# A change to a kernel

A Trainium2 kernel in raw Bass. Each change is traced through the code before it is run; then its result is given, and at the end why.

## The inputs

From the reference program:

~~~python
kernel_name = 'mk_cond_resid_d4_seqx_r8_71c83c'
~~~

The reference program's inputs, by name, type and shape:

~~~text
x: float32 [128, 32, 256]
itok_B_1_198: int32 [128]
itok_Bx257_0_4111: int32 [128, 257]
itok_B_37_3939: int32 [128]
itok_B_0_7: int32 [128]
itok_B_0_6: int32 [128]
L0_cond_weights: float32 [200, 32, 32]
L1_cond_Wq: float32 [256, 256]
L1_cond_Wk: float32 [128, 256]
L1_cond_Wv: float32 [128, 256]
L1_cond_Wo: float32 [256, 256]
L1_cond_q_norm_scale: float32 [32]
L1_cond_k_norm_scale: float32 [32]
L1_cond_k_blocks: float32 [4112, 4, 16, 32]
L1_cond_v_blocks: float32 [4112, 4, 16, 32]
L2_cond_weights: float32 [8, 32, 32]
L3_cond_W: float32 [256, 256]
L3_cond_A: float32 [8, 16, 256]
L3_cond_Bm: float32 [8, 256, 16]
L3_cond_scalings: float32 [8]
~~~

## The kernel

This version passes the check below. Parts that the changes do not touch are left out, as marked.

~~~python
import math
from contextlib import ExitStack
import concourse.bass as bass
from concourse import mybir
def cond_resid_kernel(
    nc, x, cond, table, kvlen, subj, adapt, w0, wq, wk, wv, wo, qscale, kscale, k_blocks, v_blocks, w2, w3, a3, b3, s3, out
):
    f32, bf16, i32 = mybir.dt.float32, mybir.dt.bfloat16, mybir.dt.int32
    ALU = mybir.AluOpType
    ACT = mybir.ActivationFunctionType
    AX = mybir.AxisListType
    B, C, T = x.shape
    NBLK = table.shape[1]
    POOL_BLOCKS, G, BLOCK, HD = k_blocks.shape
    H = wq.shape[0] // HD
    HPG = H // G
    KVD = G * HD
    WINDOW = 128
    W = 11
    WP = 12
    KEYS = W * BLOCK
    GB = 8
    ROWS = GB * W
    NG = B // GB
    TB = 128 // C
    NT = B // TB
    NS = (C + BLOCK - 2) // BLOCK + 1
    NW = NS * B
    HB = BLOCK // 2
    HK = HB * W
# ... lines 31 to 38 left out
    out_t = out.rearrange("(n b) c t -> n (b c) t", b=TB)
    k_old = k_blocks.rearrange("n g o d -> n (g o d)")
    v_old = v_blocks.rearrange("n g o d -> n (g o d)")
    q_d = nc.dram_tensor("q_spill", [NT, 128, T], f32, kind="Internal").ap()
    v_d = nc.dram_tensor("values_by_group", [NG, ROWS * BLOCK, KVD], f32, kind="Internal").ap()
    x1_d = nc.dram_tensor("x1_spill", [NT, 128, T], f32, kind="Internal").ap()
    w0_d = nc.dram_tensor("w0_picked", [B, C * C], f32, kind="Internal").ap()
    w2_d = nc.dram_tensor("w2_picked", [B, C * C], f32, kind="Internal").ap()
    new_d = nc.dram_tensor("written_blocks", [NW * BLOCK, 2 * KVD], f32, kind="Internal").ap()
    new_blocks = new_d.rearrange("(n o) c -> n (o c)", o=BLOCK)
    new_rows = new_d.rearrange("(s b o) c -> s b (o c)", b=B, o=BLOCK)
    ctx = ExitStack()
    with ctx:
        def sb(name, shape, dt=f32):
            return ctx.enter_context(nc.sbuf_tensor(name, shape, dt))
# ... lines 54 to 68 stand in the diff
        wnat = room[:, 0:20 * 128].rearrange("p (i d) -> p i d", i=20)
        same = room[:, 20 * 128:20 * 128 + NS * NW].rearrange("p (s w) -> p s w", s=NS)
        later_at = 20 * 128 + NS * NW
        later_or_same = room[:, later_at:later_at + (2 * NS - 1) * 128].rearrange("p (s b) -> p s b", b=128)
        pick_at = later_at + (2 * NS - 1) * 128
        wpick = [room[:, pick_at:pick_at + C * C], proom[:, 0:C * C]]
        kv = room[:, vg_at:vg_at + 8 * 2 * KVD].rearrange("p (u c) -> p u c", u=8)
        x1s = [vroom[:, T * u:T * u + T] for u in range(4)]
        q1s = [vroom[:, T * u:T * u + T] for u in range(4, 8)]
        xT = [troom[:, T * i:T * i + T].rearrange("p (c t) -> p c t", c=2) for i in range(2)]
# ... lines 79 to 83 left out
        x3T = [eroom[:, T * i:T * i + T].rearrange("p (c t) -> p c t", c=2) for i in (4, 5)]
        oT = [eroom[:, T * i:T * i + T].rearrange("p (h f t) -> p h f t", h=HPG, f=TB) for i in (6, 7)]
# ... lines 86 to 88 left out
        ident = sb("ident", [128, 128])
        ones = sb("ones", [128, 128])
        iota_i = sb("iota_i", [128, NW], i32)
        iota = sb("iota", [128, NW])
        key_i = sb("key_i", [128, KEYS], i32)
# ... lines 94 to 101 left out
        mask_sel = sb("mask_sel", [128, 2, 128], bf16)
# ... lines 103 to 150 left out
        stab = sb("stab", [128, 2, NT, HD])
        wkvT = sb("wkvT", [128, 2, 2 * KVD])
        wqT = sb("wqT", [128, 2, T])
        woT = sb("woT", [128, HPG, T])
        w3T = sb("w3T", [128, 2, T])
        abT = sb("abT", [128, 2, T])
        bd = sb("bd", [128, NT, 128])
        old = [sb(f"old{i}", [128, 2, G * BLOCK * HD]) for i in range(2)]
        new = [sb(f"new{i}", [128, BLOCK, 2, KVD]) for i in range(2)]
        xin = [sb(f"xin{i}", [128, T]) for i in range(4)]
        kv_idx = sb("kv_idx", [128, 8], i32)
        rp = sb("rp", [128, 5, T])
        rms = sb("rms", [128, 2, 3, H])
        qr = [sb(f"qr{i}", [128, T]) for i in range(2)]
# ... lines 165 to 176 stand in the diff
        NORM_AT = TB * HPG * C
        s_len, s_tab, s_cond, s_subj, s_adapt = (sem(n) for n in ("len_in", "table_in", "cond_in", "subj_in", "adapt_in"))
        s_gain, s_scal = sem("gain_in"), sem("scal_in")
        s_wk, s_wq, s_wo, s_w3, s_ab = (sem(n) for n in ("wkv_in", "wq_in", "wo_in", "w3_in", "ab_in"))
        s_pick = [sem("w0_picked_in"), sem("w2_picked_in")]
        s_pickw = [sem("w0_picked_out"), sem("w2_picked_out")]
        s_bd = [sem("bd0_in"), sem("bd2_in")]
        s_xin = [sem(f"x_in{i}") for i in range(4)]
        s_q = [sem(f"q_in{i}") for i in range(2)]
        s_vst = [sem(f"values_out{i}") for i in range(2)]
        s_vin = [sem(f"values_in{i}") for i in range(2)]
        s_spill = [sem(f"x1_out{i}") for i in range(4)]
        s_x1 = [sem(f"x1_in{i}") for i in range(4)]
        s_bg = [sem(f"base_in{i}") for i in range(4)]
        s_bs = [sem(f"base_out{i}") for i in range(2)]
        s_scat = [sem(f"tokens_out{i}") for i in range(8)]
        s_gold = [sem(f"old_in{i}") for i in range(2)]
        s_gnew = [sem(f"new_in{i}") for i in range(2)]
        s_out = [sem(f"out_done{i}") for i in range(2)]
        s_cchain = sem("constant_made")
        s_dset = sem("setup_op")
        s_wrow, s_later, s_places, s_relay, s_reads = (sem(n) for n in ("wrow_ps", "later_ps", "positions_ps", "relay_ps", "reads_ps"))
        s_wt, s_wtc, s_trig, s_perm, s_w3i = (sem(n) for n in ("weights_turned", "weights_copied", "trig_ready", "base_permuted", "w3_plus_i"))
        s_zero, s_zfill, s_crow = sem("old_zeroed"), sem("second_blocks_zeroed"), sem("crow_ps")
        s_order = [sem(f"old_reordered{i}") for i in range(2)]
        s_gix = [sem("old_index_staged"), sem("new_index_staged")]
        s_look, s_passed, s_sp_passed = sem("slot_looked_up"), sem("pool_passed"), sem("sync_passed")
        s_l0, s_xtc, s_tr1, s_kvp, s_kvc, s_qc, s_x1c = (
            sem(n) for n in ("l0_done", "x1T_copied", "x1_turned", "kvq_projected", "kv_copied", "q_copied", "x1_copied"))
        s_kr, s_ms, s_rstd, s_rope = (sem(n) for n in ("k_roped", "ms_ready", "rstd_ready", "rope_op"))
        s_tix = sem("token_index_staged")
        s_qk, s_max, s_exp, s_rec, s_rrep, s_pt, s_ptc, s_pv = (
# ... lines 209 to 226 stand in the diff
            return [(kind, n)] if 0 <= n < NT else []
        def prep_steps(k):
            grp, table = k // 8 + 1, PREP if k >= 0 else FIRST_PREP
            if not 0 <= grp < NG:
                return []
            return [(kind, grp if u is None else 2 * grp + u) for kind, u in table.get(k % 8, [])]
        def rotated_tiles(k):
            grp = k // 8 + 1
            return [2 * grp + ROTATE[k % 8]] if 1 <= grp < NG and k % 8 in ROTATE else []
# ... lines 236 to 249 stand in the diff
        def rope_of_pair(pair):
            return pair + {12: 1}.get(pair, 2) if isinstance(pair, int) and pair >= 12 else pair
        def rope_of_tile(tile):
            return 12 + 2 * tile if isinstance(tile, int) and tile < 2 else NT // 2 + tile
        def misc(step, it):
            bank, before = place[step]
            return bank, before + PER_LOOP[bank] * it
        def await_bank(eng, step, it):
            bank, before = misc(step, it)
            if not isinstance(before, int) or before > 0:
                eng.wait_ge(s_empty[bank], before)
        def await_step(eng, step, it):
            bank, before = misc(step, it)
            eng.wait_ge(s_full[bank], before + 1)
        def await_copied(eng, step, it):
            bank, before = misc(step, it)
            eng.wait_ge(s_empty[bank], before + 1)
        def await_keys(eng, grp, it):
            last = {place[(f"k{i}", grp)][0]: (f"k{i}", grp) for i in range(4)}
            for step in last.values():
                await_copied(eng, step, it)
        def reordered_piece(i, which, piece):
            at = slice(4 * piece, 4 * piece + 4)
            return (new[i][0:ROWS, at, which, :].rearrange("p o (g d) -> p g o d", g=G),
                    old[i][0:ROWS, which, :].rearrange("p (g o d) -> p g o d", g=G, o=BLOCK)[:, :, at, :])
        def pieces_in_slot(k, by_slot):
            if k in (0, 1):
                return 0, (2 * k, 2 * k + 1)
            kk = k + EARLY
            if k < 6 or kk // 8 + 2 >= NG:
                return 0, ()
            return kk // 8 % 2, by_slot.get(k % 8, ())
        def await_refill(eng, k, it):
            kk = max(k, 0) + EARLY
            i, fills = kk // 8 % 2, it + kk // 16 + 1
            eng.wait_ge(s_gold[i], 32 * fills + 32)
            await_keys(eng, kk // 8, it)
            eng.wait_ge(s_vst[i], 16 * fills)
# ... lines 288 to 296 left out
        def _(dve):
# ... lines 298 to 337 left out
            for j, unused in enumerate((pick[:, :], hjunk[:, 0:NBLK], crow[:, 0:NBLK])):
                put(v.scalar_tensor_tensor(unused, iota[:, 0:NBLK], slots[:, j:j + 1], tab[:, :], ALU.is_equal, ALU.mult,
                                           accum_out=blk[:, j:j + 1]))
# ... lines 341 to 429 left out
            for s, unused in enumerate((hjunk[:, :], ctab[:, 0, 0:NW // HD, :].rearrange("p n d -> p (n d)"),
                                        stab[:, 0, 0:NW // HD, :].rearrange("p n d -> p (n d)"))):
                put(v.scalar_tensor_tensor(unused, wrow[:, :], blk[:, s:s + 1], crow[:, :], ALU.is_equal, ALU.mult,
                                           accum_out=own[:, s:s + 1]))
# ... lines 434 to 442 left out
            for i, bit in enumerate((3, 2, 1, 0)):
                width -= 2 ** bit
                at = tok[:, 0, 0:C] if bit == 0 else moved[:, i % 2, 0:width]
# ... lines 446 to 498 left out
            def scale_by_rstd(dst, dst_sem, index, i):
# ... lines 500 to 503 left out
                v.tensor_tensor(dst, rp[:, 3 + i, :].rearrange("p (a h d) -> p a h d", a=outer, d=HD), per_head, ALU.mult).then_inc(dst_sem, 1)
            def look_up_half(it, h):
                at = bass.ds(6 * it + h // 2, 1)
# ... lines 507 to 509 left out
                if h % 2 == 0:
                    v.scalar_tensor_tensor(pick[:, :], iota[:, 0:NBLK], slots[:, at_blk], tab[:, :], ALU.is_equal, ALU.mult,
                                           accum_out=blk[:, at_blk]).then_inc(s_look, 1)
                else:
                    v.scalar_tensor_tensor(hjunk[:, :], wrow[:, :], blk[:, at_blk], crow[:, :], ALU.is_equal, ALU.mult,
                                           accum_out=hits[:, at]).then_inc(s_look, 1)
# ... lines 516 to 526 left out
            def rotate_queries(it, n, parts):
                at = 4 * it + n
# ... lines 529 to 584 left out
            for i in range(2):
                dve.wait_ge(s_gold[i], 32)
                for piece in range(4):
                    v.tensor_copy(*reordered_piece(i, 0, piece)).then_inc(s_order[i], 1)
                if i == 0:
                    scale_keys(3, 3)
            def make_pen(n, n0):
                v.tensor_scalar(pen_hi[:, :], keypos[:, :], tok_hi[:, bass.ds(n, 1)], None, ALU.is_gt).then_inc(s_pen1, 1)
                dve.wait_ge(s_pen1, n + 1)
                v.scalar_tensor_tensor(pen[n0 % 2][:, :], keypos[:, :], tok_lo[:, bass.ds(n, 1)], pen_hi[:, :],
                                       ALU.is_le, ALU.add).then_inc(s_pen, 1)
            def slot(it, k):
# ... lines 597 to 628 stand in the diff
                    rotate_queries(it, n, (1,))
# ... lines 630 to 635 stand in the diff
                for piece in pieces:
                    if piece == 0:
                        await_refill(dve, k, it)
                    v.tensor_copy(*reordered_piece(i, 0, piece)).then_inc(s_order[i], 1)
                for kind, n in fin_step(k):
                    bank, _ = misc((kind, n), it)
                    if kind == "x2":
                        dve.wait_ge(s_x1[n % 4], 16 * (it + n // 4) + 16)
                        await_step(dve, (kind, n), it)
                        v.tensor_tensor(x2s[n % 2][:, :], ps_m[bank][:, 0:T], xin[n % 4][:, :], ALU.add).then_inc(s_empty[bank], 1)
                    if kind == "xa":
                        await_step(dve, (kind, n), it)
                        v.tensor_tensor(xam[n % 2][:, :].rearrange("p (f t) -> p f t", f=TB),
                                        ps_m[bank][:, 0:128].rearrange("p (f t) -> p f t", f=TB),
                                        amask[:, bass.ds(16 * it + 4 * n, TB)].unsqueeze(2).broadcast_to([128, TB, C]),
                                        ALU.mult).then_inc(s_empty[bank], 1)
            run_slots(dve, slot)
        @block.gpsimd
        def _(pool):
            made = [0]
            def make(ins):
                made[0] += 1
                ins.then_inc(s_cchain, 1)
# ... lines 659 to 665 left out
            make(pool.affine_select(out=ident[:, :], in_=ident[:, :], compare_op=ALU.not_equal, fill=1.0, base=0,
                                    pattern=[[-1, 128]], channel_multiplier=1))
            assert made[0] == cmark_iota
            for i, (s_idx, idx, w) in enumerate(((s_cond, cond_i, w0), (s_subj, subj_i, w2))):
# ... lines 670 to 673 left out
                if i == 0:
                    make(pool.memset(ones[:, :], 1.0))
                    assert made[0] == cmark_ones
                    make(pool.memset(bd[:, :, :], 0.0))
                    make(pool.memset(later_or_same[:, :, :], 1.0))
                    assert made[0] == cmark_bd + 1
            settled()
            make(pool.affine_select(out=later_or_same[:, 0:NS - 1, :], in_=later_or_same[:, 0:NS - 1, :], compare_op=ALU.is_ge,
                                    fill=0.0, base=0, pattern=[[0, NS - 1], [-1, 128]], channel_multiplier=1))
            make(pool.affine_select(out=later_or_same[:, NS - 1:, :], in_=later_or_same[:, NS - 1:, :], compare_op=ALU.is_gt,
                                    fill=0.0, base=0, pattern=[[0, NS], [-1, 128]], channel_multiplier=1))
            assert made[0] == cmark_masks
            make(pool.memset(mask_sel[:, :, :], 0.0))
# ... lines 687 to 693 stand in the diff
                                    pattern=[[-C, TB], [0, HPG], [-1, C]], channel_multiplier=1))
            assert made[0] == cmark_all
            pool.wait_ge(s_dset, mark["base"])
            pool.wait_ge(s_zero, 2)
            pool.wait_ge(s_zfill, 16)
            pool.wait_ge(s_pickw[0], 16)
            for i in range(2):
# ... lines 701 to 705 left out
            for r in range(2):
                at = wnat[:, 12 + 3 * r, :]
                pool.tensor_tensor(out=at, in0=at, in1=ident[:, :], op=ALU.add).then_inc(s_w3i, 1)
            def past_waits():
                pool.sem_inc(s_passed, 1)
# ... lines 711 to 713 left out
            def pair(it, p, following):
                tile0, u0, index = 8 * it + 2 * p, 2 * p, 4 * it + p
                for u in (u0, u0 + 1):
                    if not isinstance(it, int) or it > 0:
                        pool.wait_ge(s_scat[u], 16 * it)
                    past_waits()
# ... lines 720 to 727 left out
                past_waits()
                for u in (u0, u0 + 1):
                    pool.indirect_dma_start(out=new_d, out_offset=bass.IndirectOffsetOnAxis(ap=kv_idx[:, u:u + 1], axis=0),
                                            in_=kv[:, u, :], in_offset=None,
                                            bounds_check=NW * BLOCK - 1, oob_is_err=False).then_inc(s_scat[u], 16)
            def stage_index(i, j, g2):
                past_waits()
                pool.tensor_copy(g_idx[0:ROWS, 2 * i + j:2 * i + j + 1], rd_idx[0:ROWS, j, bass.ds(g2, 1)]).then_inc(s_gix[j], 1)
            def gather_old(i, g2):
                stage_index(i, 0, g2)
                pool.wait_ge(s_gix[0], g2 + 1)
                past_waits()
# ... lines 740 to 743 left out
            def gather_new(i, g2, reordered):
                stage_index(i, 1, g2)
                pool.wait_ge(s_gix[1], g2 + 1)
                pool.wait_ge(s_order[i], reordered)
                past_waits()
# ... lines 749 to 766 left out
            pool.wait_ge(s_order[0], 8)
            gather_old(0, 2)
            for u in range(8):
                pool.wait_ge(s_scat[u], 16 * (NT // 8))
            for i in range(2):
                gather_new(i, i, 8)
            def slot(it, k):
# ... lines 774 to 779 stand in the diff
                    gather_old(1 - i, 2 * it + grp + 1)
                if j == 4 and k > 0 and grp < NG:
                    fills = it + kk // 16 + 1
                    pool.wait_ge(s_gnew[i], 16 * fills)
                    gather_new(i, 2 * it + grp, 8 * fills + 8)
            run_slots(pool, slot)
        @block.sync
        def _(sp):
# ... lines 788 to 797 left out
            for i, wd in enumerate((w0_d, w2_d)):
                sp.wait_ge(s_dset, mark[f"w{i}"])
                sp.dma_start(wd, wpick[i][:, :]).then_inc(s_pickw[i], 16)
                if i == 0:
                    sp.wait_ge(s_pickw[0], 16)
                    for f in range(TB):
                        sp.dma_start(bd[C * f:C * f + C, :, C * f:C * f + C],
                                     w0_d.rearrange("(n f) (c d) -> f c n d", f=TB, d=C)[f]).then_inc(s_bd[0], 16)
            def past_waits():
                sp.sem_inc(s_sp_passed, 1)
            def load_and_spill(n, u, load):
# ... lines 809 to 814 left out
                past_waits()
# ... lines 816 to 837 left out
            for f in range(TB):
                sp.dma_start(bd[C * f:C * f + C, :, C * f:C * f + C],
                             w2_d.rearrange("(n f) (c d) -> f c n d", f=TB, d=C)[f]).then_inc(s_bd[1], 16)
            def slot(it, k):
                grp = k // 8 + 1
                for n in rotated_tiles(k - 2):
                    if n + 2 < NT:
                        sp.wait_ge(s_rope, ROPE * rope_of_tile(4 * it + n) + ROPE)
                        past_waits()
                        sp.dma_start(qs[n % 2][:, :], q_d[4 * it + n + 2, :, :]).then_inc(s_q[n % 2], 16)
                if grp < NG:
                    i, fills = grp % 2, it + grp // 2
                    if k % 8 == 0:
                        sp.wait_ge(s_gnew[i], 16 * fills + 16)
                        past_waits()
                        sp.dma_start(v_d[2 * it + grp, :, :].rearrange("(r o) c -> r o c", o=BLOCK), new[i][0:ROWS, :, 1, :]).then_inc(s_vst[i], 16)
                    if k % 8 == 3:
# ... lines 855 to 864 stand in the diff
                        sp.dma_start(xin[n % 4][:, :], x1_d[4 * it + n + 4, :, :]).then_inc(s_x1[n % 4], 16)
                    if kind == "x4":
                        await_copied(sp, (kind, n), it)
                        sp.dma_start(out_t[4 * it + n, :, :], x4s[n % 2][:, :]).then_inc(s_out[n % 2], 16)
            run_slots(sp, slot)
            for u in range(2):
                sp.wait_ge(s_out[u], 16 * (NT // 2) + 16)
        @block.scalar
        def _(act):
# ... lines 874 to 876 left out
            for i in range(2):
                a.activation(old[i][:, :, :].rearrange("p k c -> p (k c)"), zcol[:, :].broadcast_to([128, 2 * G * BLOCK * HD]), ACT.Copy).then_inc(s_zero, 1)
# ... lines 879 to 883 left out
            act.dma_start(scal_col[:, :], s3.rearrange("(a u) -> a u", u=1).broadcast_to([NA, RANK])).then_inc(s_scal, 16)
            for at, w, s_w in ((4, wq, s_wq), (8, wo, s_wo), (12, w3, s_w3)):
                for r in range(2):
                    rows = w[128 * r:128 * r + 128, :]
                    if w is wo:
                        for h in range(HPG):
                            act.dma_start(wnat[:, at + 2 * r + h, :].rearrange("p (g d) -> p g d", g=G),
                                          rows.rearrange("o (g h d) -> o g h d", g=G, h=HPG)[:, :, h, :]).then_inc(s_w, 16)
                    else:
                        act.dma_start(wnat[:, at + 2 * r:at + 2 * r + 2, :], rows.rearrange(halves, c=2)).then_inc(s_w, 16)
# ... lines 894 to 897 left out
            def copy_weights(i, dst, src):
                act.wait_ge(s_wt, i + 1)
                a.activation(dst[:, :, :].rearrange("p c o -> p (c o)"), src[:, :], ACT.Copy).then_inc(s_wtc, 1)
# ... lines 901 to 909 left out
            a.activation(trig[:, 0, :, :], trig[:, 0, :, :], ACT.Copy, scale=-2.0, bias=1.0).then_inc(s_trig, 1)
            def permute_base(i, j):
                act.wait_ge(s_bg[2 * i + j], 16)
                a.activation(new[i][:, :, j, :].rearrange("p o (g d) -> p g o d", g=G),
                             old[i][:, j, :].rearrange("p (g o d) -> p g o d", g=G, o=BLOCK), ACT.Copy).then_inc(s_perm, 1)
                if j == 1:
                    act.wait_ge(s_perm, 2 * i + 2)
                    act.dma_start(new_rows[(0, NS - 1)[i]], new[i][:, :, :, :].rearrange("p o k c -> p (o k c)")).then_inc(s_bs[i], 16)
            def copy_x1T(n, u):
# ... lines 919 to 921 left out
                a.activation(xT[u % 2][:, :, :].rearrange("p c t -> p (c t)"), ps[u % 2][:, 0:T], ACT.Copy).then_inc(s_xtc, 1)
            def copy_kv_x1(n, u, turn):
# ... lines 924 to 926 left out
                a.activation(kv[:, u, :], ps[4 + u % 2][:, 0:2 * KVD], ACT.Copy).then_inc(s_kvc, 1)
                if turn is not None or u >= 4:
                    act.wait_ge(s_spill[u % 4], 32 * (2 * (0 if turn is None else turn) + u // 4))
                a.activation(x1s[u % 4][:, :], ps[2 + u % 2][:, 0:T], ACT.Copy).then_inc(s_x1c, 1)
                a.activation(q1s[u % 4][:, :], ps[4 + u % 2][:, 2 * KVD:2 * KVD + T], ACT.Copy).then_inc(s_qc, 1)
# ... lines 932 to 946 left out
                eight(8 * it, it, False)
            eight(NT - 8, NT // 8 - 1, True)
            a.activation(exp_of_zero[:, :], zcol[:, :], ACT.Exp)
            for i in range(2):
                act.wait_ge(s_gold[i], 32)
                for piece in range(4):
# ... lines 953 to 997 stand in the diff
                    if kind == "qT":
                        await_step(act, (kind, n), it)
                        a.activation(qT[n // 2 % 2][:, TB * (n % 2):TB * (n % 2) + TB, :, :],
                                     m[:, 0:HPG * 128].rearrange("p (h f t) -> p f h t", h=HPG, f=TB),
                                     ACT.Copy, scale=SCALE).then_inc(s_empty[bank], 1)
            run_slots(act, slot)
        @block.tensor
        def _(pe):
            mm, turn_over = nc.tensor.matmul, nc.tensor.transpose
            def turn_weights(i, bank):
                o = bank[:, :].rearrange("p (c o) -> p c o", c=2)
                for c in range(2):
                    for r in range(2):
# ... lines 1011 to 1017 left out
                        last = turn_over(dst, src, ident[:, :])
                last.then_inc(s_wt, 1)
            def row_in_every_partition(s_done):
                mm(ps[6][:, 0:NW], ones[:, :], diag[:, :, :].rearrange("p s b -> p (s b)"), start=True, stop=True).then_inc(s_done, 1)
            def relay(rows, bank):
                for at, i in enumerate(rows):
                    last = mm(bank[:, NT * at:NT * at + NT], spread[:, i, :], of_tile[:, :], start=True, stop=True)
# ... lines 1025 to 1033 left out
            for s in range(NS):
                for t in range(NS):
                    last = mm(ps[7][:, s * (BLOCK + 1):(s + 1) * (BLOCK + 1)], same[:, t, 128 * s:128 * s + 128], valid[:, t, :],
                              start=(t == 0), stop=(t == NS - 1))
            last.then_inc(s_later, 1)
# ... lines 1039 to 1044 left out
            pe.wait_ge(s_bd[0], 16 * TB)
            pe.wait_ge(s_wtc, 3)
            pe.wait_ge(s_dset, mark["placed"])
            def first_stage(n, u, turn):
# ... lines 1049 to 1051 left out
                for c in range(2):
                    last = mm(ps[u % 2][:, 128 * c:128 * c + 128], xin[u % 4][:, 128 * c:128 * c + 128],
                              bd[:, bass.ds(n, 1), :].rearrange("p a b -> p (a b)"), start=True, stop=True)
                last.then_inc(s_l0, 1)
            def project(n, u):
# ... lines 1057 to 1061 left out
                for c in range(2):
                    last = turn_over(ps[2 + u % 2][:, 128 * c:128 * c + 128], xT[u % 2][:, c, :], ident[:, :])
                last.then_inc(s_tr1, 1)
                for c in range(2):
                    mm(ps[4 + u % 2][:, 0:2 * KVD], xT[u % 2][:, c, :], wkvT[:, c, :], start=(c == 0), stop=(c == 1))
                for c in range(2):
                    last = mm(ps[4 + u % 2][:, 2 * KVD:2 * KVD + T], xT[u % 2][:, c, :], wqT[:, c, :], start=(c == 0), stop=(c == 1))
                last.then_inc(s_kvp, 1)
# ... lines 1070 to 1093 left out
            mm(ps[7][:, 128:128 + B], ones[:, :], adiag[:, :], start=True, stop=True).then_inc(s_reads, 1)
# ... lines 1095 to 1101 left out
            def misc_step(it, kind, n):
                bank, _ = misc((kind, n), it)
                m = ps_m[bank]
                if kind == "qT":
                    pe.wait_ge(s_qrd, 4 * it + n + 1)
                    await_bank(pe, (kind, n), it)
                    for h in range(HPG):
# ... lines 1109 to 1120 stand in the diff
                    for h in range(HPG):
                        last = mm(m[:, 0:T], oT[n % 2][:, h, :, :].rearrange("p f t -> p (f t)"), woT[:, h, :],
                                  start=(h == 0), stop=(h == HPG - 1))
                if kind == "x3":
                    if n == 0:
                        pe.wait_ge(s_bd[1], 16 * TB)
                    await_copied(pe, ("x2", n), it)
                    await_bank(pe, (kind, n), it)
                    for c in range(2):
                        last = mm(m[:, 128 * c:128 * c + 128], x2s[n % 2][:, 128 * c:128 * c + 128],
                                  bd[:, bass.ds(4 * it + n, 1), :].rearrange("p a b -> p (a b)"), start=True, stop=True)
                if kind == "xa":
                    await_copied(pe, ("x3", n), it)
                    await_bank(pe, (kind, n), it)
                    for c in range(2):
                        last = mm(m[:, 0:128], abT[:, 0, 128 * c:128 * c + 128], x3T[n % 2][:, c, :], start=(c == 0), stop=(c == 1))
                if kind == "x4":
                    await_copied(pe, ("xa", n), it)
                    await_bank(pe, (kind, n), it)
                    for c in range(2):
                        mm(m[:, 0:T], x3T[n % 2][:, c, :], w3T[:, c, :], start=(c == 0), stop=False)
                    last = mm(m[:, 0:T], xam[n % 2][:, :], abT[:, 1, :], start=False, stop=True)
# ... lines 1143 to 1149 stand in the diff
                        pe.wait_ge(s_pen, 4 * it + n + 1)
# ... lines 1151 to 1200 stand in the diff
        "L1_cond_v_blocks", "L2_cond_weights", "L3_cond_W", "L3_cond_A", "L3_cond_Bm", "L3_cond_scalings"]
_OUTS = [((128, 32, 256), "float32")]
def kernel(**inputs):
    import numpy as _np
    import concourse.bacc as _bacc
    from concourse import mybir as _mybir
    from concourse.bass_utils import run_bass_kernel_spmd as _run
# ... lines 1208 to 1219 left out
~~~

## The check

Each version is built for the chip and then run in the instruction-level simulator with its race detector on. The run must end, and the outputs must be finite and agree with the reference within bounds. A version can fail by a data race, a semaphore race, a deadlock, NaN or inf, wrong values, a read of memory that it has not written, or a refusal by the build. The simulator fills memory that was never written with NaN and refuses most reads of bytes that still belong to an earlier tile. The race detector takes semaphore waits and drains, with what follows from them, as order. Queue order serves between TensorE's matmuls and transposes, except in the row-tile case below; on another engine it does not order a compute instruction's write after an earlier compute instruction's read, whatever the distance. It also counts as data races, when nothing orders them, two engines on one PSUM bank and 32-partition quadrant, reads included; two matmuls from different row tiles of one tiling mode into one bank and quadrant; and two Pool instructions in which different Q7 cores both read or both write the same 16 partitions, the cores being counted from each operand's start partition. A wait on an engine's compute instruction covers its earlier compute instructions. Most reads of SBUF or PSUM bytes last written under another tensor's name are refused, padding included.

## Change 1, to the kernel above

~~~diff
--- before.py
+++ after.py
@@ -54,15 +54,14 @@
         def sem(name):
             return ctx.enter_context(nc.semaphore(name))
         room = sb("blocks_room", [128, 4 * BLOCK * ROWS])
-        turned = room[:, 0:2 * BLOCK * ROWS].rearrange("p (i f w o) -> p i f w o", i=2, o=BLOCK, w=W)
+        turned = room[:, 0:2 * BLOCK * ROWS].rearrange("p (i f c o w) -> p i f c o w", i=2, f=GB, c=2, w=W)
         kT = [turned[:, i] for i in (0, 1)]
         vg_at = 2 * BLOCK * ROWS
         qs = [room[:, vg_at + GB * 2 * KVD + T * i:vg_at + GB * 2 * KVD + T * i + T] for i in range(2)]
         proom = sb("p_room", [128, 4 * HPG * KEYS])
-        probs = proom[:, :].rearrange("p (i s k) -> p i s k", i=4, s=HPG)
-        pex = [probs[:, i] for i in (0, 1)]
+        pex = proom[:, 0:G * KEYS].rearrange("p (g k) -> p g k", g=G)
         troom = sb("pT_room", [128, 2 * 2 * HPG * 128])
-        pT = [troom[0:HK, 512 * i:512 * i + 512].rearrange("p (s c r) -> p s c r", s=2, c=2) for i in range(2)]
+        pT = troom[0:HK, :].rearrange("p (g c r) -> p g c r", g=G, c=2)
         vroom = sb("v_room", [128, GB * 2 * KVD])
         vg = [half[0:HK, :].rearrange("p (f c d) -> p f c d", f=GB, c=2)
               for half in (room[:, vg_at:vg_at + GB * 2 * KVD], vroom)]
@@ -165,12 +164,12 @@
         qT = [sb(f"qT{i}", [128, GB, HPG, C]) for i in range(2)]
         pen_hi = sb("pen_hi", [128, KEYS])
         pen = [sb(f"pen{i}", [128, KEYS], bf16) for i in range(2)]
-        nmax = sb("nmax", [128, 4, HPG])
+        nmax = sb("nmax", [128, 2, G])
         rsum = sb("rsum", [128, 2, G])
         rrec = sb("rrec", [128, 2, G])
         rrep = sb("rrep", [128, 2, G * HD])
         norm = [sb(f"norm{i}", [128, TB * HPG * C]) for i in range(2)]
-        ps_u = [ctx.enter_context(nc.psum_tensor(f"unit_banks{i}", [128, 2, 512], f32)) for i in range(2)]
+        ps_u = [ctx.enter_context(nc.psum_tensor(f"score_banks{i}", [128, 2, 512], f32)) for i in range(2)]
         ps = [ps_u[i // 2][:, i % 2, :] for i in range(4)] + [
             ctx.enter_context(nc.psum_tensor(f"bank{i}", [128, 512], f32)) for i in range(4, 8)]
         ps_o, ps_m = ps[5], [ps[6], ps[7], ps[4]]
@@ -209,18 +208,19 @@
             sem(n) for n in ("qk_done", "max_done", "exp_done", "rec_done", "rec_spread", "p_turned", "pT_copied", "pv_done"))
         s_nt, s_ntc = sem("norm_turned"), sem("norm_copied")
         s_oc, s_pen1, s_pen, s_qrd = (sem(n) for n in ("oT_copied", "pen_half", "pen_ready", "q_roped"))
-        s_full = [sem("prep_full0"), sem("prep_full1"), sem("end_full")]
-        s_empty = [sem("prep_empty0"), sem("prep_empty1"), sem("end_empty")]
+        s_full = [sem(f"misc_full{i}") for i in range(3)]
+        s_empty = [sem(f"misc_empty{i}") for i in range(3)]
         block = ctx.enter_context(nc.Block())
         mark = {}
         cmark_iota, cmark_ones, cmark_bd, cmark_masks = 5, 6, 7, 10
         cmark_all = cmark_masks + 4 + HALF
-        PREP = {0: [("k0", None)], 1: [("k1", None)], 2: [("k2", None)], 3: [("qT", 0)], 4: [("k3", None)], 7: [("qT", 1)]}
+        PREP = {1: [("k0", None)], 2: [("k1", None)], 3: [("k2", None), ("qT", 0)], 5: [("k3", None)], 7: [("qT", 1)]}
         FIRST_PREP = {0: [("qT", 0)], 1: [("qT", 1)], 2: [("k0", None)], 3: [("k1", None)], 4: [("k2", None)],
                       5: [("k3", None)]}
         ROTATE = {0: 0, 4: 1}
-        FIN = {3: ("x2", 7), 0: ("x3", 8), 1: ("xa", 9), 2: ("x4", 10)}
-        LAST = 4 * (NT - 1) + 10
+        FIN = {1: ("x2", 5), 2: ("x3", 6), 3: ("xa", 7), 0: ("x4", 8)}
+        LAST = 4 * (NT - 1) + 8
+        BANK = {"x4": 0, "x3": 0, "qT": 0, "x2": 1, "xa": 1, "k0": 2, "k1": 2, "k2": 2, "k3": 2}
         def fin_step(k):
             kind, lag = FIN[k % 4]
             n = (k - lag) // 4
@@ -236,14 +236,11 @@
         place = {}
         served = [0, 0, 0]
         for k in range(-8, LAST + 1):
-            for step in prep_steps(k):
-                bank = (served[0] + served[1]) % 2
+            for step in fin_step(k) + prep_steps(k):
+                bank = BANK[step[0]]
                 place[step] = (bank, served[bank])
                 served[bank] += 1
-            for step in fin_step(k):
-                place[step] = (2, served[2])
-                served[2] += 1
-        PER_LOOP = [6, 6, 16]
+        PER_LOOP = [12, 8, 8]
         LOOPS = B // 16 - 2
         EARLY = 3
         ROPE = 6
@@ -597,32 +594,30 @@
                 b = 16 * it + k
                 if k == -8:
                     make_pen(0, 0)
-                if 0 <= k < B:
-                    dve.wait_ge(s_qk, b + 1)
-                    v.tensor_reduce(nmax[:, k % 4, :], ps_u[k % 2][:, :, 0:KEYS], AX.X, ALU.max, negate=True).then_inc(s_max, 1)
-                if k % 4 == 2 and 0 <= (k - 6) // 4 < NT:
-                    n = (k - 6) // 4
-                    dve.wait_ge(s_pv, 16 * it + 4 * n + 4)
-                    dve.wait_ge(s_ntc, 4 * it + n + 1)
-                    v.tensor_tensor(oT[n % 2][:, :, :, :].rearrange("p h f t -> p f h t"),
-                                    ps_o[:, 0:NORM_AT].rearrange("p (f h t) -> p f h t", f=TB, h=HPG),
-                                    norm[n % 2][:, :].rearrange("p (f h t) -> p f h t", f=TB, h=HPG), ALU.mult).then_inc(s_oc, 1)
-                if k % 2 == 0 and 0 <= (k - 2) // 2 < B // 2:
-                    j = (k - 2) // 2
-                    dve.wait_ge(s_exp, b)
-                    v.reciprocal(rrec[:, j % 2, :], rsum[:, j % 2, :]).then_inc(s_rec, 1)
-                    dve.wait_ge(s_rec, 8 * it + j + 1)
-                    if j >= 2:
-                        dve.wait_ge(s_nt, 8 * it + j - 1)
-                    v.tensor_copy(rrep[:, j % 2, :].rearrange("p (g d) -> p g d", g=G),
-                                  rrec[:, j % 2, :].unsqueeze(2).broadcast_to([128, G, HD])).then_inc(s_rrep, 1)
+                if k % 2 == 0 and 0 <= k < B:
+                    dve.wait_ge(s_qk, 8 * it + k // 2 + 1)
+                    for half in range(2):
+                        v.tensor_reduce(nmax[:, k // 2 % 2, 2 * half:2 * half + 2], ps_u[half][:, :, 0:KEYS], AX.X, ALU.max,
+                                        negate=True).then_inc(s_max, 1)
                 for kind, n in prep_steps(k) if k < 0 else prep_steps(k - 1) if k > 0 else []:
                     bank, _ = misc((kind, n), it)
                     if kind in ("k0", "k1", "k2", "k3"):
                         await_step(dve, (kind, n), it)
-                        o = 4 * int(kind[1])
-                        v.tensor_copy(kT[n % 2][:, :, :, o:o + 4].rearrange("p f w o -> p o f w"),
+                        c, o = int(kind[1]) % 2, 4 * (int(kind[1]) // 2)
+                        v.tensor_copy(kT[n % 2][:, :, c, o:o + 4, :].rearrange("p f o w -> p o f w"),
                                       ps_m[bank][:, 0:4 * ROWS].rearrange("p (o f w) -> p o f w", o=4, w=W)).then_inc(s_empty[bank], 1)
+                if k % 4 == 0 and 0 <= (k - 4) // 4 < NT:
+                    n = (k - 4) // 4
+                    dve.wait_ge(s_ntc, 4 * it + n + 1)
+                    dve.wait_ge(s_pv, 8 * it + 2 * n + 2)
+                    v.tensor_tensor(oT[n % 2][:, :, :, :].rearrange("p h f t -> p f h t"),
+                                    ps_o[:, 0:NORM_AT].rearrange("p (f h t) -> p f h t", f=TB, h=HPG),
+                                    norm[n % 2][:, :].rearrange("p (f h t) -> p f h t", f=TB, h=HPG), ALU.mult).then_inc(s_oc, 1)
+                for kind, n in fin_step(k):
+                    bank, _ = misc((kind, n), it)
+                    if kind == "x3":
+                        await_step(dve, (kind, n), it)
+                        v.tensor_copy(x3T[n % 2][:, :, :].rearrange("p c t -> p (c t)"), ps_m[bank][:, 0:T]).then_inc(s_empty[bank], 1)
                 for n in rotated_tiles(k - 2):
                     scale_queries(it, n)
                 for n in rotated_tiles(k - 1):
@@ -630,6 +625,15 @@
                 for n in rotated_tiles(k):
                     dve.wait_ge(s_q[n % 2], 16 * (2 * it + n // 2) + 16)
                     rotate_queries(it, n, (0,))
+                if k % 2 == 1 and 0 <= k < B:
+                    j = k // 2
+                    dve.wait_ge(s_exp, b + 1)
+                    v.reciprocal(rrec[:, j % 2, :], rsum[:, j % 2, :]).then_inc(s_rec, 1)
+                    dve.wait_ge(s_rec, 8 * it + j + 1)
+                    if j >= 2:
+                        dve.wait_ge(s_nt, 8 * it + j - 1)
+                    v.tensor_copy(rrep[:, j % 2, :].rearrange("p (g d) -> p g d", g=G),
+                                  rrec[:, j % 2, :].unsqueeze(2).broadcast_to([128, G, HD])).then_inc(s_rrep, 1)
                 if 0 <= k < B - 4 and k % 4 == 3:
                     make_pen(4 * it + k // 4 + 1, k // 4 + 1)
                 i, pieces = pieces_in_slot(k, {6: (0, 1), 7: (2,), 0: (3,)})
@@ -687,7 +691,7 @@
             make(pool.memset(halfpow[:, :], -0.5))
             for i in range(HALF):
                 make(pool.memset(inv[:, i:i + 1], 1.0 / 10000.0 ** (i / HALF)))
-            make(pool.iota(key_i[:, :], pattern=[[1, KEYS]], base=0, channel_multiplier=0))
+            make(pool.iota(key_i[:, :], pattern=[[1, 2], [2, HB], [BLOCK, W]], base=0, channel_multiplier=0))
             settled()
             sel_v = mask_sel[:, :, :].rearrange("p s (f h t) -> p (s f) h t", h=HPG, t=C)
             make(pool.affine_select(out=sel_v, in_=sel_v, compare_op=ALU.not_equal, fill=NEG, base=0,
@@ -774,6 +778,12 @@
                 b = 16 * it + k
                 for n in rotated_tiles(k):
                     rstd(rope_of_tile(4 * it + n), n % 2)
+                i, pieces = pieces_in_slot(k, {6: (0,), 7: (1, 2), 0: (3,)})
+                for piece in pieces:
+                    if piece == 0:
+                        await_refill(pool, k, it)
+                        past_waits()
+                    pool.tensor_copy(*reordered_piece(i, 1, piece)).then_inc(s_order[i], 1)
                 kk = k + EARLY
                 i, j, grp = (kk // 8) % 2, kk % 8, kk // 8 + 2
                 if j == 3 and k >= 0 and grp + 1 < NG:
@@ -855,10 +865,11 @@
                         sp.wait_ge(s_vst[i], 16 * fills + 16)
                         if grp >= 2:
                             past_waits()
-                            sp.wait_ge(s_pv, 16 * it + GB * (grp - 1))
+                            sp.wait_ge(s_pv, 8 * it + GB // 2 * (grp - 1))
                         past_waits()
-                        sp.dma_start(vg[i][:, :, :, :].rearrange("p f c d -> p (f c) d"),
-                                     v_d[2 * it + grp, :, :].rearrange("(a p) d -> p a d", p=HK)).then_inc(s_vin[i], 16)
+                        by_key = v_d[2 * it + grp, :, :].rearrange("(f w o c) d -> o w f (c d)", f=GB, w=W, c=2)
+                        for o in range(HB):
+                            sp.dma_start(vg[i][W * o:W * o + W, :, :, :].rearrange("p f c d -> p f (c d)"), by_key[o]).then_inc(s_vin[i], 16)
                 for kind, n in fin_step(k):
                     if kind == "x2" and n + 4 < NT:
                         await_copied(sp, (kind, n), it)
@@ -953,45 +964,36 @@
                     a.activation(*reordered_piece(i, 1, piece), ACT.Copy).then_inc(s_order[i], 1)
             def slot(it, k):
                 b = 16 * it + k
-                if k % 4 == 2 and 0 <= (k - 6) // 4 < NT:
-                    n = (k - 6) // 4
-                    act.wait_ge(s_pv, 16 * it + 4 * n + 4)
+                if k % 4 == 0 and 0 <= (k - 4) // 4 < NT:
+                    n = (k - 4) // 4
                     act.wait_ge(s_nt, 8 * it + 2 * n + 2)
                     if n >= 2:
                         act.wait_ge(s_oc, 4 * it + n - 1)
                     a.activation(norm[n % 2][:, :], ps_o[:, NORM_AT:2 * NORM_AT], ACT.Copy).then_inc(s_ntc, 1)
-                if 0 <= k - 1 < B:
+                if k % 2 == 0 and 0 <= k < B:
+                    if k >= 4:
+                        act.wait_ge(s_rec, 8 * it + k // 2 - 1)
+                    for half in range(2):
+                        act.wait_ge(s_max, b + half + 1)
+                        for i in range(2):
+                            g = 2 * half + i
+                            last = a.activation(pex[:, g, :], ps_u[half][:, i, 0:KEYS], ACT.Exp,
+                                                bias=nmax[:, k // 2 % 2, g:g + 1], accum_out=rsum[:, k // 2 % 2, g:g + 1])
+                        last.then_inc(s_exp, 1)
+                if k % 2 == 1 and 0 <= k < B:
                     if k >= 3:
-                        act.wait_ge(s_pv, b - 2)
-                    act.wait_ge(s_pt, b)
-                    a.activation(pT[(k - 1) % 2].rearrange("p s c r -> p s (c r)"), ps_u[(k - 1) % 2][0:HK, :, 0:2 * 128],
-                                 ACT.Copy).then_inc(s_ptc, 1)
-                if 0 <= k < B:
-                    act.wait_ge(s_max, b + 1)
-                    if k >= 2:
-                        act.wait_ge(s_pt, b - 1)
-                    if k >= 4 and k % 2 == 0:
-                        act.wait_ge(s_rec, 8 * it + k // 2 - 1)
-                    for i in range(2):
-                        g = 2 * (k % 2) + i
-                        last = a.activation(pex[k % 2][:, i, :], ps_u[k % 2][:, i, 0:KEYS], ACT.Exp,
-                                            bias=nmax[:, k % 4, i:i + 1], accum_out=rsum[:, k // 2 % 2, g:g + 1])
-                    last.then_inc(s_exp, 1)
-                for kind, n in fin_step(k):
+                        act.wait_ge(s_pv, 8 * it + k // 2)
+                    for half in range(2):
+                        act.wait_ge(s_pt, b + half)
+                        a.activation(pT[:, 2 * half:2 * half + 2, :, :].rearrange("p g c r -> p g (c r)"), ps_u[half][0:HK, :, 0:2 * 128],
+                                     ACT.Copy).then_inc(s_ptc, 1)
+                for kind, n in fin_step(k - 1):
                     bank, _ = misc((kind, n), it)
-                    if kind == "x3":
-                        await_step(act, (kind, n), it)
-                        a.activation(x3T[n % 2][:, :, :].rearrange("p c t -> p (c t)"), ps_m[bank][:, 0:T], ACT.Copy).then_inc(s_empty[bank], 1)
                     if kind == "x4":
-                        if k >= 8:
+                        if k >= 9:
                             act.wait_ge(s_out[n % 2], 16 * (2 * it + n // 2) + 16)
                         await_step(act, (kind, n), it)
                         a.activation(x4s[n % 2][:, :], ps_m[bank][:, 0:T], ACT.Copy).then_inc(s_empty[bank], 1)
-                i, pieces = pieces_in_slot(k, {6: (0,), 7: (1,), 0: (2, 3)})
-                for piece in pieces:
-                    if piece == 0:
-                        await_refill(act, k, it)
-                    a.activation(*reordered_piece(i, 1, piece), ACT.Copy).then_inc(s_order[i], 1)
                 for kind, n in prep_steps(k):
                     bank, _ = misc((kind, n), it)
                     m = ps_m[bank]
@@ -1109,12 +1111,12 @@
                         last = turn_over(m[:, 128 * h:128 * h + 128],
                                          qr[n % 2][:, 128 * h:128 * h + 128], ident[:, :])
                 if kind[0] == "k":
-                    i, o0 = n % 2, 4 * int(kind[1])
+                    i, odd, o0 = n % 2, int(kind[1]) % 2, 4 * (int(kind[1]) // 2)
                     if kind == "k0":
                         pe.wait_ge(s_gnew[i], 16 * (it + n // 2) + 16)
                     await_bank(pe, (kind, n), it)
                     for o in range(4):
-                        last = turn_over(m[:, ROWS * o:ROWS * o + ROWS], new[i][0:ROWS, o0 + o, 0, :], ident[0:ROWS, 0:ROWS])
+                        last = turn_over(m[:, ROWS * o:ROWS * o + ROWS], new[i][0:ROWS, 2 * (o0 + o) + odd, 0, :], ident[0:ROWS, 0:ROWS])
                 if kind == "x2":
                     pe.wait_ge(s_oc, 4 * it + n + 1)
                     await_bank(pe, (kind, n), it)
@@ -1143,7 +1145,7 @@
                 last.then_inc(s_full[bank], 1)
             def slot(it, k):
                 b = 16 * it + k
-                if 0 <= k < B:
+                if k % 2 == 0 and 0 <= k < B:
                     grp, f, n = k // 8, k % 8, k // 4
                     if k % 4 == 0:
                         await_copied(pe, ("qT", n), it)
@@ -1151,50 +1153,50 @@
                     if f == 0:
                         await_keys(pe, grp, it)
                     if k >= 2:
-                        pe.wait_ge(s_ptc, b - 1)
-                    scores = ps_u[k % 2]
-                    for i in range(2):
-                        mm(scores[:, i, 0:KEYS], mask_sel[:, k // 2 % 2, :], pen[n % 2][:, :], start=True, stop=False)
-                    for i in range(2):
-                        rows = slice(HD * (2 * (k % 2) + i), HD * (2 * (k % 2) + i) + HD)
-                        for f2 in range(2):
-                            f = 2 * (k // 2 % 4) + f2
-                            last = mm(scores[HPG * C * f2:HPG * C * f2 + HPG * C, i, 0:KEYS],
-                                      qT[grp % 2][rows, f, :, :].rearrange("p h t -> p (h t)"),
-                                      kT[grp % 2][rows, f, :, :].rearrange("p w o -> p (w o)"), start=False, stop=True)
+                        pe.wait_ge(s_ptc, b)
+                    for g in range(G):
+                        mm(ps_u[g // 2][:, g % 2, 0:KEYS], mask_sel[:, k // 2 % 2, :], pen[n % 2][:, :], start=True, stop=False)
+                    for f2 in range(2):
+                        for g in range(G):
+                            rows = slice(HD * g, HD * g + HD)
+                            last = mm(ps_u[g // 2][HPG * C * f2:HPG * C * f2 + HPG * C, g % 2, 0:KEYS],
+                                      qT[grp % 2][rows, f + f2, :, :].rearrange("p h t -> p (h t)"),
+                                      kT[grp % 2][rows, f + f2, :, :, :].rearrange("p c o w -> p (c o w)"), start=False, stop=True)
                     last.then_inc(s_qk, 1)
-                if 0 <= k - 1 < B:
-                    pe.wait_ge(s_exp, b)
-                    for i in range(2):
+                if k % 2 == 0 and 0 <= k - 2 < B:
+                    kb = k - 2
+                    pe.wait_ge(s_ptc, b)
+                    if kb % GB == 0:
+                        pe.wait_ge(s_vin[kb // GB % 2], 16 * HB * (it + kb // 16) + 16 * HB)
+                    if kb % 4 == 0 and kb >= 4:
+                        pe.wait_ge(s_oc, 4 * it + kb // 4)
+                    if kb % 4 == 2:
+                        pe.wait_ge(s_ntc, 4 * it + kb // 4 + 1)
+                    for f2 in range(2):
+                        f = kb % GB + f2
+                        col = HPG * C * (f % TB)
                         for c in range(2):
-                            last = turn_over(ps_u[(k - 1) % 2][0:HK, i, 128 * c:128 * c + 128],
-                                             pex[(k - 1) % 2][:, i, HK * c:HK * c + HK], ident[:, :])
-                    last.then_inc(s_pt, 1)
-                if k % 2 == 1 and 0 <= (k - 3) // 2 < B // 2:
-                    j = (k - 3) // 2
-                    pe.wait_ge(s_rrep, 8 * it + j + 1)
-                    at = NORM_AT + 128 * (j % 2)
-                    turn_over(ps_o[:, at:at + 128], rrep[:, j % 2, :], ident[:, :]).then_inc(s_nt, 1)
+                            for g in range(G):
+                                last = mm(ps_o[HD * g:HD * g + HD, col:col + HPG * C], vg[kb // GB % 2][:, f, c, HD * g:HD * g + HD],
+                                          pT[:, g, c, HPG * C * f2:HPG * C * f2 + HPG * C], start=(c == 0), stop=(c == 1))
+                    last.then_inc(s_pv, 1)
+                if k % 2 == 1 and 0 <= k - 1 < B:
+                    for half in range(2):
+                        pe.wait_ge(s_exp, b + half)
+                        for i in range(2):
+                            for c in range(2):
+                                last = turn_over(ps_u[half][0:HK, i, 128 * c:128 * c + 128],
+                                                 pex[:, 2 * half + i, HK * c:HK * c + HK], ident[:, :])
+                        last.then_inc(s_pt, 1)
                 for kind, n in fin_step(k):
                     misc_step(it, kind, n)
                 for kind, n in prep_steps(k):
                     misc_step(it, kind, n)
-                if 0 <= k - 2 < B:
-                    kb = k - 2
-                    pe.wait_ge(s_ptc, b - 1)
-                    if kb % GB == 0:
-                        pe.wait_ge(s_vin[kb // GB % 2], 16 * (it + kb // 16) + 16)
-                    if kb % 4 == 0 and kb >= 4:
-                        pe.wait_ge(s_oc, 4 * it + kb // 4)
-                    for f2 in range(2):
-                        f = 2 * (kb // 2 % 4) + f2
-                        col = HPG * C * (f % TB)
-                        for c in range(2):
-                            for i in range(2):
-                                g = 2 * (kb % 2) + i
-                                last = mm(ps_o[HD * g:HD * g + HD, col:col + HPG * C], vg[kb // GB % 2][:, f, c, HD * g:HD * g + HD],
-                                          pT[kb % 2][:, i, c, HPG * C * f2:HPG * C * f2 + HPG * C], start=(c == 0), stop=(c == 1))
-                    last.then_inc(s_pv, 1)
+                if k % 2 == 1 and 0 <= k - 1 < B:
+                    j = k // 2
+                    pe.wait_ge(s_rrep, 8 * it + j + 1)
+                    at = NORM_AT + 128 * (j % 2)
+                    turn_over(ps_o[:, at:at + 128], rrep[:, j % 2, :], ident[:, :]).then_inc(s_nt, 1)
             run_slots(pe, slot)
 _INS = ["x", "itok_B_1_198", "itok_Bx257_0_4111", "itok_B_37_3939", "itok_B_0_7", "itok_B_0_6", "L0_cond_weights", "L1_cond_Wq",
         "L1_cond_Wk", "L1_cond_Wv", "L1_cond_Wo", "L1_cond_q_norm_scale", "L1_cond_k_norm_scale", "L1_cond_k_blocks",
~~~

### Trace

**Step 1. The hunks.**
- Views: `kT` becomes (f c o w), `pex` one [128,4,176] view of `proom`, `pT` one [88,4,2,128] view of `troom`.
- `nmax` becomes [128,2,G]; PSUM and semaphore names change.
- Tables `PREP`, `FIN`, `LAST`, `BANK`, `PER_LOOP` change, and `place` follows `BANK`.
- DVE: one pair of sequences per even slot, reciprocal at odd slots, `x3T` copy taken over from ACT.
- Pool: new iota order for `key_i`; the value reorder pieces arrive from ACT.
- SP: eight value loads per group; the `s_pv` threshold is halved.
- ACT: exp at even slots, `pT` copies at odd slots, `x4` one slot late.
- PE: k steps take alternate positions; scores, transposes, PV and norm transposes are regrouped.

**Step 2. Sizes.** C=32, T=256, TB=4, NT=32. The code's sizes fit G=4, HD=32, HPG=2, BLOCK=16: KEYS=176, HK=88, HB=8. `turned` holds 2·16·88=2816 columns, and 2·8·2·11=352 gives o=8. `pex` takes 704 of 1408 columns. `troom` is 1024 = 4·2·128. All views fit.

**Step 3. Does every user agree on the key order?** k0 turns positions 0,2,4,6 into c=0, o=0..3; k1 turns 1,3,5,7 into c=1; k2 and k3 fill o=4..7. Key index is 88c+11o+w, position 16w+2o+c. The iota `[[1, 2], [2, HB], [BLOCK, W]]` gives c+2o+16w, 176 values, in that order. The values: `(f w o c) d -> o w f (c d)` into partitions `W*o:W*o+W` gives partition 11o+w and chunk c. `pex[:, g, HK*c:HK*c+HK]` cuts the same chunks. The three orders agree.

**Step 4. Bank counts.** In 16 slots bank 0 serves x4, x3, qT four times each (12), bank 1 serves x2 and xa (8), bank 2 serves eight k steps. `PER_LOOP = [12, 8, 8]` matches. PE issues `fin_step` and then `prep_steps`, the order of `place`. `s_empty[0]` is raised by both ACT and DVE, but `await_bank` admits each step only after the preceding one was emptied, so the increments have one order.

**Step 5. Is the first use of a bank free?** Bank 2 is `ps[4]`, first written by k0 at slot -6 with no bank wait. The last prologue reader is ACT's q copy for u=6. k0 waits for `s_gnew`, whose gather waits for all eight `s_scat`; the u=7 scatter depends on ACT's later kv copy. An ACT wait covers earlier copies, so that read is ordered, as far as the partly printed scatter path shows. `ps_o` gets its first transpose at slot 1 after `s_rrep`, which follows `s_exp` from ACT. Closed likewise.

**Step 6. The pair pipeline.** Slot 0: PE scores raise `s_qk` to 1; DVE raises `s_max` to 1 and 2; ACT waits b+half+1 = 1, 2 and raises `s_exp` to 1, 2. Slot 1: PE waits `s_exp` 1, 2; ACT waits `s_pt` 1, 2 and raises `s_ptc` to 2. Slot 2: scores and PV wait for 2. At slot 16, it=0, scores wait `s_ptc` 16, which eight pairs give. The last, slot 126, leaves PV at slot 128, where `k - 2 < B` still holds.

Single-buffered `pex`: the slot 2 exp waits for `s_max`, hence `s_qk` of scores issued after the slot 1 transposes. Single `pT`: the slot 3 copy waits for `s_pv` 1, the PV of kb=0. `nmax[0]` is rewritten at slot 4, after DVE waited `s_exp` at slot 1. `rsum[0]` is rewritten at slot 4 after `s_rec` 1. `rrec[0]` at slot 5 is ordered behind the slot 1 copy by `s_max`, ACT and `s_exp`.

**Step 7. PSUM conflicts and bits.** Exp of half 0 and reduction of half 1 touch different banks. Transposes of a half wait for its exp. In scores each bank g receives the mask matmul first and then only row tile g, so different row tiles go to different banks. In PV, c=0 for four g starts four separate quadrants, then c=1 adds; the Trainium skill, on PSUM, limits a `first_mm` clear to the quadrants written, so no g spoils another.

`ps_o`, n=0: the norm transpose j=1 is at slot 3; ACT copies at slot 4 after `s_nt` 2; PE holds the kb=2 PV for `s_ntc` 1; DVE reads after `s_pv` 2. The j=2 transpose at slot 5 waits `s_rrep` 3, issued by DVE after that read. The kb=4 PV waits `s_oc` 1. No overlap remains.

**Step 8. Tile tail.** x2 at slot 5 waits `s_oc` 1 from slot 4. x3 at slot 6 waits for x2 and for bank 0. xa at 7 waits x3 on DVE, x4 at 8 waits xa, and ACT empties x4 at slot 9. Then x3 of n=1 at slot 10 can enter. `x3T[n % 2]` is rewritten by DVE after PE's x3 step, later in the queue than x4 of n-2.

**Step 9. Does the last x4 reach ACT?** `LAST` = 124+8 = 132, and ACT handles `fin_step(k - 1)`, so x4 of tile 31 needs slot 133. `run_slots` is left out. If it ends at `LAST`, SP hangs at `await_copied`; if it runs one slot further, nothing is missing. The printed lines do not decide this.

**Step 10. Value loads.** Each fill raises `s_vin` by 8·16=128; PE waits for 128 times the fills. The next fill of a buffer waits for `s_pv`: at k=11, grp=2, the count is 4, the PV of kb=6, group 0 complete. No later DMA can fill the count early. The Trainium skill, on DMA, requires the full count, and that is what is waited for. Each load has shapes [11,8,256] on both sides.

**Step 11. Pool pieces.** Slots 0 and 1 do pieces 0,1 and 2,3; later 6:(0), 7:(1,2), 0:(3), four in all, with DVE four: `s_order` grows by 8. At k=6 `await_refill` wants k3 of group 1 emptied; PE does it at 5 and DVE at slot 6 before its own refill wait. `s_vst[1]` 16 comes from slot 0. `gather_new` at slot 9 waits for all eight pieces. The operands are SBUF only, legal on Pool. At slot 8 `gather_old` hits the other buffer, whose pieces ended by slot 1 and were waited for there.

**Step 12. Key timing.** k0 of group 1 at slot 1 is copied at 2, k1 at 3, k2 at 4, k3 at 6, all before scores at 8. For later odd groups `kT[1]` was last read two groups earlier, and DVE has waited for a later `s_qk`. `pen[0]` is rewritten at slot 7 after `s_qk` of slot 6.

**Step 13. Weighing.** No disagreement was found in counts, layouts or orders. The riskiest new access is ACT's overwrite of the single `pex`, closed by `dve.wait_ge(s_qk, 8 * it + k // 2 + 1)` through `s_max`. The open point is the hidden end of `run_slots`, which could hang the last tile; hidden scratch waits in the rotation are a lesser one. The forecast is a pass.

Verdict before the run: it passes the check (chance of passing: 77 in 100).

### Result

The version deadlocked.

~~~text
DeadlockException: Deadlock detected!
simulate(): machine quiescent with 5 timeline(s) still parked — deadlock:
  The program has branches, so an instruction said to be still to come may never run.
  Core 0: SP is stuck at I-2693 (DMACopy, kernel.py:879): misc_empty0 (Sem207) is 95 and must be >= 96. Everything found on this core that adds to it has run; DVE I-1540 (TensorCopy, kernel.py:620) is the last in program order.
  Core 0: PE is stuck at I-5565 (EventSemaphore, just after kernel.py:1144): barrier_Pool_Activation_PE_DVE_SP_release (Sem97) is 0 and must be >= 1. PL I-5572 (EventSemaphore) would add 4, but comes 1 instruction after I-5571, where PL is stuck.
  Core 0: ACT is stuck at I-5563 (EventSemaphore, just after kernel.py:996): barrier_Pool_Activation_PE_DVE_SP_release (Sem97) is 0 and must be >= 1. PL I-5572 (EventSemaphore) would add 4, but comes 1 instruction after I-5571, where PL is stuck.
  Core 0: DVE is stuck at I-5567 (EventSemaphore, just after kernel.py:652): barrier_Pool_Activation_PE_DVE_SP_release (Sem97) is 0 and must be >= 1. PL I-5572 (EventSemaphore) would add 4, but comes 1 instruction after I-5571, where PL is stuck.
  Core 0: PL is stuck at I-5571 (EventSemaphore, just after kernel.py:717): barrier_Pool_Activation_PE_DVE_SP_gather (Sem96) is 3 and must be >= 4. SP I-5568 (Drain, just after kernel.py:879) would add 1, but comes 3 instructions after I-2693, where SP is stuck.
~~~

## Trying a fix

Step 9 found this fault: SP waits for the last x4 to be emptied, `misc_empty0` 96 = 3·32, but it stays at 95. ACT's `fin_step(k - 1)` needs slot 133 and the slots likely end at `LAST` = 132. One more slot is needed.

~~~diff
--- before.py
+++ after.py
@@ -220,5 +220,5 @@
         ROTATE = {0: 0, 4: 1}
         FIN = {1: ("x2", 5), 2: ("x3", 6), 3: ("xa", 7), 0: ("x4", 8)}
-        LAST = 4 * (NT - 1) + 8
+        LAST = 4 * (NT - 1) + 9
         BANK = {"x4": 0, "x3": 0, "qT": 0, "x2": 1, "xa": 1, "k0": 2, "k1": 2, "k2": 2, "k3": 2}
         def fin_step(k):
~~~

With `LAST` = 133, ACT reaches `fin_step(132)`, copies x4 of tile 31 and raises `misc_empty0` to 96, so SP can store it. Slot 133 adds no step to `place`, since x2 would need n = 32, and its k is past B for all pair work. The risk is that the left-out `run_slots` does not take its end from `LAST`, or that a race or wrong value was hidden behind the deadlock. Chance of passing: 88 in 100.

The patched version passed the check.

The pass confirms that slot 133 supplies the missing copy; that `run_slots` takes its end from `LAST` was a guess at left-out lines, which the result bears out. The patch cures the fault and gives up no part of the change: it adds a slot and no wait. The other delayed consumer, DVE's `prep_steps(k - 1)`, ends long before `LAST` and needs no mending. The patched version was not run on a chip.

## Why change 1 failed

The rule comes from the code's own wait and count: a wait for at least a count is met only if enough increments are issued, so the last slot must cover each engine's latest share of a step. Before the change ACT took `fin_step(k)` in the slot that `LAST` names, and that protected the last tile.

The increment is absent from the program, so a chip would hang too (not run). The Trainium skill, on debugging hangs, names an unsatisfiable semaphore wait as a usual cause.

The trace in hindsight. Step 9 had the fault in hand, then closed with "The printed lines do not decide this", and step 13 forecast a pass on the hope of an extra slot.

The end of `run_slots` is left out, but two printed lines spoke for it, without proving it. `for k in range(-8, LAST + 1)` treats `LAST` as the last slot. The old `LAST = 4 * (NT - 1) + 10` matched the x4 lag of 10, with ACT copying in that same slot. The diff kept that match at 8 while delaying one consumer by a slot, so the margin went from zero to minus one. The passing run of the patched version agrees with this reading.

Step 8 is right that "ACT empties x4 at slot 9" for the first tile, and step 9 carried the shift to tile 31. The 12 bank 0 steps per 16 slots that step 4 counted are right too, but no step set the total over all tiles against the increments issued.

To carry over. When a change moves one engine's share of a pipeline step to a later slot, recompute the last slot for that engine and compare it with the loop's end constant. Also total the increments over all tiles against the final wait.
